# Three cross-attention rounds over a long context, then a residual MLP

A Trainium2 kernel in raw Bass, and a series of changes to it. Each change is traced through the code, then its result is given.

Each round runs attention for 8 batches of 7 query tiles (56 tiles of 128 rows) against a context of 1500 tokens, inside loops over the batch. The sync engine loads context, mask and weights; the Pool, scalar and vector engines normalise the first round's context and split fp32 operands into high and low parts; the tensor engine forms scores, transposes and products in PSUM. Scalar and vector engines compute the softmax, and `o_row`, which takes in `o_low`, holds a tile's output before it is turned through PSUM bank 7 into `qo`. Between rounds come the head projections and layer norms, and an MLP ends the kernel. Order between engines comes from counting semaphores with thresholds built from round, batch, tile and step, and from the `phase` barrier that four engines raise in `drain`.

## The inputs

The reference program's inputs, by name, type and shape:

~~~text
x: float32 [8, 56, 256]
ctx_2048: float32 [8, 1500, 256]
mask_BxS2_bf1: bool [8, 1500]
L0_xattn_Wq: float32 [256, 256]
L0_xattn_Wk: float32 [256, 256]
L0_xattn_Wv: float32 [256, 256]
L0_xattn_Wo: float32 [256, 256]
L0_xattn_ln_gamma: float32 [256]
L0_xattn_ln_beta: float32 [256]
L0_xattn_gate: float32 [1]
L1_xattn_ln1_scale: float32 [256]
L1_xattn_ln1_offset: float32 [256]
L1_xattn_wq1: float32 [256, 2048]
L1_xattn_bq1: float32 [2048]
L1_xattn_wk1: float32 [256, 2048]
L1_xattn_bk1: float32 [2048]
L1_xattn_wv1: float32 [256, 2048]
L1_xattn_bv1: float32 [2048]
L1_xattn_wo1: float32 [2048, 256]
L1_xattn_bo1: float32 [256]
L1_xattn_bias_k1: float32 [1, 1, 16, 128]
L1_xattn_bias_v1: float32 [1, 1, 16, 128]
L1_xattn_ln2_scale: float32 [256]
L1_xattn_ln2_offset: float32 [256]
L1_xattn_wq2: float32 [256, 2048]
L1_xattn_bq2: float32 [2048]
L1_xattn_wk2: float32 [256, 2048]
L1_xattn_bk2: float32 [2048]
L1_xattn_wv2: float32 [256, 2048]
L1_xattn_bv2: float32 [2048]
L1_xattn_wo2: float32 [2048, 256]
L1_xattn_bo2: float32 [256]
L1_xattn_bias_k2: float32 [1, 1, 16, 128]
L1_xattn_bias_v2: float32 [1, 1, 16, 128]
L1_xattn_ln_mlp_scale: float32 [256]
L1_xattn_ln_mlp_offset: float32 [256]
L1_xattn_w_fc1: float32 [256, 1024]
L1_xattn_b_fc1: float32 [1024]
L1_xattn_w_fc2: float32 [1024, 256]
L1_xattn_b_fc2: float32 [256]
~~~

## The kernel

This version passes the check below. Parts that the changes do not touch are left out, as marked.

~~~python
from contextlib import ExitStack
import concourse.bass as bass
from concourse import mybir
F32 = mybir.dt.float32
F32R = mybir.dt.float32r
U8 = mybir.dt.uint8
ALU = mybir.AluOpType
ACT = mybir.ActivationFunctionType
AX = mybir.AxisListType
P = 128
B = 8
TQ = 56
D = 256
DH = D // P
S = 1500
H = 16
HD0 = D // H
K = 128
NQ = B * TQ
ROWS = H * TQ
TILES = ROWS // P
GT = B * TILES
CH = -(-S // P)
TAIL = S - (CH - 1) * P
SB = S // 3
GRP = CH // 3
F = 1024
EPS = 1e-5
PAD = P
QBUF = [t % 2 if t < TILES - 1 else 2 for t in range(TILES)]
HPC = P // HD0
def build(nc, io):
    with ExitStack() as ctx:
        def sb(name, shape, dt=F32):
            return ctx.enter_context(nc.sbuf_tensor(name, shape, dt))
        def sem(name):
            return ctx.enter_context(nc.semaphore(name))
        ps = ctx.enter_context(nc.psum_tensor("ps", [P, 8, 512], F32))
# ... lines 39 to 50 left out
        AR = 6144
        ar = sb("ar", [P, AR])
        RR = 7936
# ... lines 54 to 68 left out
        def at(t, off, *shape):
            n = 1
            for s in shape:
                n *= s
            v = t[:, off:off + n]
            if len(shape) == 2:
                v = v.rearrange("p (a b) -> p a b", b=shape[1])
            if len(shape) == 3:
                v = v.rearrange("p (a b c) -> p a b c", b=shape[1], c=shape[2])
            return v
# ... lines 79 to 115 left out
        NV = 0
        V = {}
# ... lines 118 to 142 left out
        LN_V = 12
        N_CONST = 20
# ... lines 145 to 149 left out
        def f(v):
            return v.bitcast(F32)
        def wait_apart(eng, semaphore, value):
            value = value if isinstance(value, int) else eng.to_reg(value)
            eng.wait_ge(s["phase"], 4)
            eng.wait_ge(semaphore, value)
        def drain(eng, k):
            eng.drain().then_inc(s["phase"], 1)
            eng.wait_ge(s["phase"], 4 * k)
        A_BASE = {1: 0, 2: 32}
        O_BASE = {1: 16, 2: 48}
        O_BASE_I = {O_BASE[1]: 1, O_BASE[2]: 2}
        M_BASE = 64
        W1 = {("a", 1): ("wq1", "wk1"), ("a", 2): ("wq2", "wk2"), ("o", 1): ("wv1", "wo1"),
              ("o", 2): ("wv2", "wo2"), ("m", 0): ("fc1", "fc2")}
        SCALE = float(K) ** -0.5
        SCALE0 = float(HD0) ** -0.5
        def qo_tile(g):
            return qo[:, :, bass.ds(PAD + g * P, P)]
        def qo_head(h):
            v = qo[:, :, PAD:PAD + B * ROWS].rearrange("p e (b r) -> p e b r", b=B)
            return v[:, :, :, bass.ds(h * TQ, TQ)]
        @block.sync
        def _(sp):
            n_const = 0
            for name, dst in (("g0", V["g0"]), ("b0", V["b0"]), ("s1", V["s1"]), ("o1", V["o1"]),
# ... lines 176 to 178 left out
                              ("bv2", hb[:, 3, :])):
                sp.dma_start(dst, io[name]).then_inc(s["const_dma"], 16)
                n_const += 1
            sp.dma_start(gate_t[:, 0:1], io["gate"].partition_broadcast(P)).then_inc(s["const_dma"], 16)
            sp.dma_start(gam_b[:, :], io["g0row"].partition_broadcast(P)).then_inc(s["const_dma"], 16)
            sp.dma_start(bet_b[:, :], io["b0row"].partition_broadcast(P)).then_inc(s["const_dma"], 16)
            sp.dma_start(xt[:, :, :], io["xt"].rearrange("(e p) q -> p e q", p=P)).then_inc(s["const_dma"], 16)
            assert n_const + 4 == N_CONST
            sp.dma_start(at(ar, 0, 2, D), io["wq0t"].rearrange("(e p) q -> p e q", p=P)).then_inc(s["w0_in"], 16)
            sp.dma_start(at(ar, 512, 2, D), io["wk0"].rearrange("(e p) q -> p e q", p=P)).then_inc(s["w0_in"], 16)
            def load_context(r, b, nxt):
                bc = r * B + nxt
                src = io["ctx_t"][bass.ds(b, 1), :, :].rearrange("o (e p) t -> p (o e) t", p=P)
                body = io["ctx"][bass.ds(b, 1), 0:(CH - 1) * P, :].rearrange("o (c p) d -> p (o c) d", p=P)
                tail = io["ctx"][bass.ds(b, 1), (CH - 1) * P:S, :].rearrange("o p d -> p o d")
                wait_apart(sp, s["ct_hi"], 3 * bc)
                wait_apart(sp, s["ct_lo_v"], 2 * bc)
                wait_apart(sp, s["ct_lo_p"], bc)
                sp.dma_start(raw_t[:, :, :], src).then_inc(s["rawt_in"], 16)
                wait_apart(sp, s["cx_hi"], 3 * bc)
                wait_apart(sp, s["cx_lo"], 3 * bc)
                sp.dma_start(raw[:, 0:CH - 1, :], body).then_inc(s["raw_in"], 16)
                sp.dma_start(raw[0:TAIL, CH - 1:CH, :], tail).then_inc(s["raw_in"], 16)
            def token_stats(b):
                wait_apart(sp, s["stat_row"], b + 1)
                sp.dma_start(st_d, mv_row[:, :]).then_inc(s["stat_out"], 16)
                wait_apart(sp, s["stat_out"], 16 * (b + 1))
                flat = st_d.rearrange("c p -> (c p)")
                wait_apart(sp, s["at_p"], 4 * b)
                sp.dma_start(mu_b, flat[0:S].partition_broadcast(P)).then_inc(s["stat_in"], 16)
                sp.dma_start(rs_b, flat[CH * P:CH * P + S].partition_broadcast(P)).then_inc(s["stat_in"], 16)
            def load_mask(b):
                src = io["mask"][bass.ds(b, 1), :].rearrange("o t -> (o t)").partition_broadcast(P)
                if not isinstance(b, int):
                    wait_apart(sp, s["mask_ready"], b)
                sp.dma_start(mask_u8[:, :], src)\
                    .then_inc(s["mask_in"], 16)
            sp.wait_ge(s["seed"], 1)
            load_context(0, 0, 0)
            sp.wait_ge(s["phase"], 8)
            load_mask(0)
            token_stats(0)
            with sp.Fori(0, B - 1) as b:
                load_mask(b + 1)
                load_context(0, b + 1, b + 1)
                token_stats(b + 1)
            def step_weights(kind, i, n, base, slot, fresh):
                first, second = W1[(kind, i)]
                w0 = io[first].rearrange("(e p) k -> p e k", p=P)[:, :, bass.ds(n * P, P)]
                w1 = io[second][bass.ds(n * P, P), :]
                if kind == "a":
                    rows = [io[f"{name}{i}"].rearrange("h k -> (h k)")[bass.ds(n * P, P)].partition_broadcast(P)
                            for name in ("biask", "bk")]
                if not fresh:
                    wait_apart(sp, s["w_split"], 2 * base + 2 * n - 2)
                    if kind == "a":
                        wait_apart(sp, s["prod_ready"], A_BASE[i] // 2 + n - 1)
                sp.dma_start(w_raw[:, slot, 0:D].rearrange("p (e k) -> p e k", e=DH), w0)\
                    .then_inc(s[f"w_in{slot}"], 16)
                sp.dma_start(w_raw[:, slot, D:2 * D], w1).then_inc(s[f"w_in{slot}"], 16)
                if kind == "a":
                    for c in (0, 1):
                        sp.dma_start(dk_raw[:, slot, c * P:(c + 1) * P], rows[c]).then_inc(s[f"dk_in{slot}"], 16)
            def weights(kind, i, steps, base):
                for n in (0, 1):
                    step_weights(kind, i, n, base, n, True)
                with sp.Fori(1, steps // 2) as m:
                    for slot in (0, 1):
                        step_weights(kind, i, 2 * m + slot, base, slot, False)
            load_context(1, 0, 0)
            sp.wait_ge(s["phase"], 12)
            sp.dma_start(at(ar, 0, 2, D), io["wv0t"].rearrange("(e p) q -> p e q", p=P)).then_inc(s["w0_in"], 16)
            sp.dma_start(at(ar, 512, 2, D), io["wo0t"].rearrange("(e p) q -> p e q", p=P)).then_inc(s["w0_in"], 16)
            sp.wait_ge(s["phase"], 16)
            for i in (1, 2):
                for n, name in enumerate((f"bq{i}h", f"biask{i}", f"bk{i}")):
                    sp.dma_start(cb[:, n * P:(n + 1) * P], io[name]).then_inc(s["small_in"], 16)
                weights("a", i, H, A_BASE[i])
                sp.wait_ge(s["small_dve"], 6 * (i - 1) + 2)
                sp.dma_start(lb_d.rearrange("(b h q) -> h b q", b=B, h=H),
# ... lines 259 to 281 left out
        def _(pool):
# ... lines 283 to 297 left out
            def split0(base):
                pool.wait_ge(s["w0_in"], 32 * (base + 1))
                src = at(ar, 0, 4, D)
                hi = at(rr, W0_S, 4, 2 * D)[:, :, 0:D]
                lo = at(rr, W0_S, 4, 2 * D)[:, :, D:2 * D]
                pool.tensor_copy(hi, src).then_inc(s["w0_split"], 1)
                pool.wait_ge(s["w0_split"], 2 * base + 1)
                pool.tensor_tensor(lo, src, f(hi), ALU.subtract).then_inc(s["w0_split"], 1)
                pool.wait_ge(s["w0_split"], 2 * base + 2)
            split0(0)
# ... lines 308 to 314 left out
            def norm_context(b):
                wait_apart(pool, s["aggr_done"], b + 1)
                pool.tensor_scalar(mv[:, 1, :], mv[:, 1, :], EPS, None, ALU.add).then_inc(s["std_ready"], 1)
                pool.wait_ge(s["std_ready"], 2 * b + 1)
                pool.tensor_tensor(mv[:, 1, :], mv[:, 1, :], mhalf[:, :], ALU.pow).then_inc(s["std_ready"], 1)
                pool.wait_ge(s["stat_in"], 32 * (b + 1))
                pool.wait_ge(s["rawt_in"], 16 * (b + 1))
                for e in range(DH):
                    pool.tensor_tensor(raw_t[:, e, :], raw_t[:, e, :], mu_b, ALU.subtract).then_inc(s["at_p"], 1)
                for e in range(DH):
                    pool.wait_ge(s["at_p"], 4 * b + 1 + e)
                    pool.tensor_tensor(raw_t[:, e, :], raw_t[:, e, :], rs_b, ALU.mult).then_inc(s["at_p"], 1)
            def split_ct(r, b, g6):
                bc = r * B + b
                pool.wait_ge(s["ct_hi"], 3 * bc + 2)
                v = slice(SB, 2 * SB)
                pool.tensor_tensor(ct[:, 1, :, v], raw_t[:, :, v], f(ct[:, 0, :, v]), ALU.subtract)\
                    .then_inc(s["ct_lo_p"], 1)
            def split_cx(r, b):
                bc = r * B + b
                for k in range(3):
                    v = slice(GRP * k, GRP * (k + 1))
                    pool.wait_ge(s["cx_hi"], 3 * bc + k + 1)
                    pool.tensor_tensor(cx[:, v, D:2 * D], raw[:, v, :], f(cx[:, v, 0:D]), ALU.subtract)\
                        .then_inc(s["cx_lo"], 1)
            def run(r):
                if r == 0:
                    norm_context(0)
                split_ct(r, 0, None)
                split_cx(r, 0)
                with pool.Fori(0, B - 1) as b:
                    if r == 0:
                        norm_context(b + 1)
                    split_ct(r, b + 1, None)
                    split_cx(r, b + 1)
            def step_splits(kind, i, steps, base):
                def step(n, slot, first):
                    pool.wait_ge(s[f"w_in{slot}"], 16 * base + 16 * n + (32 if slot == 0 else 16))
                    if not first:
                        wait_apart(pool, s["m2"], M2_0 + base + n - 1)
                    pool.tensor_copy(w_s[:, 2 * slot, :], w_raw[:, slot, :]).then_inc(s["w_split"], 1)
                    pool.wait_ge(s["w_split"], 2 * base + 2 * n + 1)
                    pool.tensor_tensor(w_s[:, 2 * slot + 1, :], w_raw[:, slot, :], f(w_s[:, 2 * slot, :]),
                                       ALU.subtract).then_inc(s["w_split"], 1)
                    if kind == "a":
                        pool.wait_ge(s[f"dk_in{slot}"], 16 * A_BASE[i] // 2 + 16 * n + (32 if slot == 0 else 16))
                        if not first:
                            pool.wait_ge(s["prod_ready"], A_BASE[i] // 2 + n - 1)
                        pool.tensor_tensor(dk[:, slot, :], dk_raw[:, slot, 0:P], dk_raw[:, slot, P:2 * P],
                                           ALU.subtract).then_inc(s["dk_ready"], 1)
# ... lines 365 to 390 left out
        def three(eng, out, w_hi, w_lo, x_hi, x_lo, start, stop):
            eng.matmul(out, w_hi, x_hi, start=start, stop=False, skip_group_check=True)
            eng.matmul(out, w_hi, x_lo, start=False, stop=False, skip_group_check=True)
            return eng.matmul(out, w_lo, x_hi, start=False, stop=stop, skip_group_check=True)
        @block.tensor
        def _(pe):
# ... lines 397 to 421 left out
            def scores(r, b, t, g, j):
# ... lines 423 to 430 left out
                if t == 0:
                    pe.wait_ge(s["ct_hi"], 3 * bc + j + 1)
                    if j == 1:
                        pe.wait_ge(s["ct_lo_p"], bc + 1)
                    else:
                        pe.wait_ge(s["ct_lo_v"], 2 * bc + 1 + j // 2)
                v = slice(SB * j, SB * (j + 1))
                q = QBUF[t]
# ... lines 439 to 442 left out
            def transposes(r, g, k):
                gg = r * GT + g
                if k == 0:
                    pe.wait_ge(s["exp_done"], gg + 1)
                for c in range(GRP * k, GRP * (k + 1)):
                    mm = pe.transpose(ps[:, 3 + k, (c % GRP) * P:(c % GRP) * P + P], prob[:, c * P:(c + 1) * P],
                                      ident[:, :])
                mm.then_inc(s["tr"], 1)
            def turn_output(r, g):
                n = r * (GT + 1) + g + 1
                pe.wait_ge(s["o_ready"], n + 1)
                pe.wait_ge(s["o_back"], n)
                for e in range(DH):
                    mm = pe.transpose(ps[:, 7, e * P:(e + 1) * P], o_row[:, e * P:(e + 1) * P], ident[:, :])
                mm.then_inc(s["o_t"], 1)
            def turn_stats(b, outputs):
                pe.wait_ge(s["std_ready"], 2 * b + 2)
                pe.wait_ge(s["o_back"], outputs)
                pe.transpose(ps[0:2 * CH, 7, 256:256 + P], mv[:, :, :].rearrange("p a c -> p (a c)"), ident[:, :])\
                    .then_inc(s["stat_t"], 1)
            def weighted(r, b, t, g):
                gg, bc = r * GT + g, r * B + b
                pe.wait_ge(s["o_ready"], r * (GT + 1) + g + 1)
                for c in range(CH):
                    n = P if c < CH - 1 else TAIL
                    if c % GRP == 0:
                        pe.wait_ge(s["p_hi"], 3 * gg + c // GRP + 1)
                        pe.wait_ge(s["p_lo"], 3 * gg + c // GRP + 1)
                        if t == 0:
                            pe.wait_ge(s["cx_hi"], 3 * bc + c // GRP + 1)
                            pe.wait_ge(s["cx_lo"], 3 * bc + c // GRP + 1)
                    pe.matmul(ps[:, 6, :], pt[0:n, 0, c, :], cx[0:n, c, :], start=c == 0, stop=False,
                              skip_group_check=True)
# ... lines 476 to 478 left out
            def batch(r, b, last):
                for t in range(TILES):
                    g = TILES * b + t
                    nb, nt = (b, t + 1) if t < TILES - 1 else (b + 1, 0)
                    for k in range(3):
                        if not (last and t == TILES - 1):
                            scores(r, nb, nt, g + 1, k)
                        transposes(r, g, k)
                    if r == 0 and t == 4 and not last:
                        turn_stats(b + 1, r * (GT + 1) + g)
                    turn_output(r, g - 1)
                    weighted(r, b, t, g)
            def run(r):
                if r == 0:
                    turn_stats(0, 0)
                for j in range(3):
                    scores(r, 0, 0, 0, j)
                if r == 0:
                    pe.wait_ge(s["stat_row"], 1)
                with pe.Fori(0, B - 1) as b:
                    batch(r, b, False)
                batch(r, B - 1, True)
                turn_output(r, GT - 1)
# ... lines 502 to 525 left out
            def norm(n):
                for e in range(DH):
                    mm = pe.matmul(ps[:, 0, 0:NQ], mean_w[:, :], xt[:, e, :], start=e == 0, stop=e == DH - 1)
                mm.then_inc(s["ln_pe"], 1)
                pe.wait_ge(s["ln_dve"], LN_V * n + 2)
                for e in range(DH):
                    mm = pe.matmul(ps[:, 1, 0:NQ], mean_w[:, :], sq[:, e, :], start=e == 0, stop=e == DH - 1)
                mm.then_inc(s["ln_pe"], 1)
                pe.wait_ge(s["h_split"], 2 + 2 * (n + 1))
            def first_product(kind, base, n, slot, fresh):
                pe.wait_ge(s["w_split"], 2 * base + 2 * n + 2)
                if not fresh:
                    pe.wait_ge(s["h1_lo"], 4 + base + n - 1)
# ... lines 539 to 555 left out
            def second_product(kind, i, base, n, slot, first, last, fresh):
                pe.wait_ge(s["h1_lo"], 4 + base + n + 1)
                w = w_s[:, 2 * slot:2 * slot + 2, D:2 * D]
                if kind == "a" and not fresh:
                    pe.wait_ge(s["qe_act"], H * i + n - 1)
                    pe.wait_ge(s["qe_dve"], H * i + n - 1)
                for e in range(DH):
                    out = ps[:, 2 + 2 * slot + e, 0:NQ] if kind == "a" else ps[:, 6 + e, 0:NQ]
                    mm = three(pe, out, w[:, 0, e * P:e * P + P], w[:, 1, e * P:e * P + P], h1[:, 2 * slot, :],
                               h1[:, 2 * slot + 1, :], kind == "a" or first, kind == "a" or last)
                mm.then_inc(s["m2"], 1)
            def products(kind, i, steps, base):
                def pair(m, first, last):
                    for slot in (0, 1):
                        n = 2 * m + slot
                        if not (last and slot):
                            first_product(kind, base, n + 1, 1 - slot, first and slot == 0)
                        second_product(kind, i, base, n, slot, first and slot == 0, last and slot == 1, first)
                first_product(kind, base, 0, 0, True)
                pair(0, True, False)
                with pe.Fori(1, steps // 2 - 1) as m:
                    pair(m, False, False)
                pair(steps // 2 - 1, False, True)
            for i in (1, 2):
                norm(i - 1)
                products("a", i, H, A_BASE[i])
                pe.wait_ge(s["u_ready"], H * i)
                pe.wait_ge(s["qe_act"], H * i + H)
                pe.wait_ge(s["qe_dve"], H * i + H)
# ... lines 585 to 588 left out
                pe.transpose(ps[:, 3, 0:GT], tiles_row[:, :], ident[0:GT, 0:GT]).then_inc(s["small_pe"], 1)
                drain(pe, 3 * i + 2)
                run(i)
                drain(pe, 3 * i + 3)
                pe.transpose(ps[0:GT, 2, 0:P], pbq[:, :], ident[:, :]).then_inc(s["small_pe"], 1)
                pe.wait_ge(s["small_dve"], 6 * (i - 1) + 5)
                pe.wait_ge(s["small_dve"], 6 * (i - 1) + 6)
                products("o", i, H, O_BASE[i])
                drain(pe, 3 * i + 4)
            norm(2)
            products("m", 0, F // P, M_BASE)
            drain(pe, 11)
        @block.scalar
        def _(act):
            act.wait_ge(s["const_dma"], 16 * N_CONST)
            act.activation(gate_t[:, 1:2], gate_t[:, 0:1], ACT.Tanh).then_inc(s["gate_ready"], 1)
            drain(act, 1)
            act.activation(at(rr, X0, 2, DH * NQ)[:, 0, :], xt[:, :, :].rearrange("p e q -> p (e q)"), ACT.Copy)\
                .then_inc(s["h_split"], 1)
            for jc in (0, 1):
                act.wait_ge(s["m1"], jc + 1)
                act.activation(at(rr, QT0, 4, NQ)[:, jc, :], ps[:, jc, 0:NQ], ACT.Copy, scale=SCALE0)\
                    .then_inc(s["h1_hi"], 1)
            def q_back(h, bank, scale, done):
                dst = qo_head(h)[:, 0, :, :]
                wait_apart(act, s["m2"], done)
                act.activation(dst, ps[:, bank, 0:NQ].rearrange("p (b q) -> p b q", b=B), ACT.Copy, scale=scale)\
                    .then_inc(s["qe_act"], 1)
            for h in range(H):
                q_back(h, 2 + 2 * (h % 2), 1.0, h + 1)
            drain(act, 2)
            def split_ct(r, b):
                bc = r * B + b
                if r == 0:
                    act.wait_ge(s["at_ready"], 2 * bc + 2)
                else:
                    act.wait_ge(s["rawt_in"], 16 * (bc + 1))
                for j in range(3):
                    v = slice(SB * j, SB * (j + 1))
                    if not isinstance(b, int):
                        act.wait_ge(s["scores"], r * 3 * GT + 3 * TILES * b - 2 + j)
                    act.activation(ct[:, 0, :, v], raw_t[:, :, v], ACT.Copy).then_inc(s["ct_hi"], 1)
            def split_cx(r, b):
                bc = r * B + b
                if r:
                    act.wait_ge(s["raw_in"], 32 * (bc + 1))
                act.wait_ge(s["pv"], r * GT + TILES * b)
                for k in range(3):
                    if r == 0:
                        act.wait_ge(s["a_ready"], 3 * bc + k + 1)
                    v = slice(GRP * k, GRP * (k + 1))
                    act.activation(cx[:, v, 0:D], raw[:, v, :], ACT.Copy).then_inc(s["cx_hi"], 1)
            def split_q(r, t, g):
                src = qo_tile(g)
                if not isinstance(g, int) or g >= 2:
                    wait_apart(act, s["scores"], 3 * (r * GT + g - 1))
                act.activation(qt[:, 2 * QBUF[t], :, :], src, ACT.Copy).then_inc(s["q_hi"], 1)
            def softmax(r, g):
                gg = r * GT + g
                logit = lbq[:, bass.ds(g, 1)]
                act.wait_ge(s["rinv_ready"], gg)
                wait_apart(act, s["neg_ready"], gg + 1)
                if r:
                    act.activation(extra[:, :], logit, ACT.Exp, bias=negm[:, :])\
                        .then_inc(s["extra_exp"], 1)
                    act.wait_ge(s["tr"], 3 * gg)
                    src = ps[:, 0:3, 0:SB]
                else:
                    src = prob[:, 0:S].rearrange("p (j t) -> p j t", j=3)
                act.activation(prob[:, 0:S].rearrange("p (j t) -> p j t", j=3), src, ACT.Exp,
                               bias=negm[:, :], accum_out=rowsum[:, :]).then_inc(s["exp_done"], 1)
            def turn_output(r, g, stats_of=None):
                n = r * (GT + 1) + g + 1
                if stats_of is not None:
                    act.wait_ge(s["o_t"], n + 1)
                    turn_stats(stats_of)
                dst = qo_tile(g)
                wait_apart(act, s["o_t"], n + 1)
                act.activation(dst,
                               ps[:, 7, 0:D].rearrange("p (e r) -> p e r", e=DH), ACT.Copy).then_inc(s["o_back"], 1)
            def turn_stats(b):
                act.wait_ge(s["stat_t"], b + 1)
                act.wait_ge(s["stat_out"], 16 * b)
                act.activation(mv_row[:, :], ps[0:2 * CH, 7, 256:256 + P], ACT.Copy).then_inc(s["stat_row"], 1)
            def batch(r, b, last):
                for t in range(TILES):
                    g = TILES * b + t
                    gg = r * GT + g
                    for k in range(3):
                        act.wait_ge(s["tr"], 3 * gg + k + 1)
# ... lines 679 to 681 left out
                    if not (last and t >= TILES - 2):
                        split_q(r, (t + 2) % TILES, g + 2)
                    turn_output(r, g - 1, b + 1 if r == 0 and t == 4 and not last else None)
                    if not (last and t == TILES - 1):
                        softmax(r, g + 1)
                    if t == 5 and not last:
                        split_ct(r, b + 1)
                    act.wait_ge(s["pv"], gg + 1)
                    act.wait_ge(s["rinv_ready"], gg + 1)
                    act.wait_ge(s["o_ready"], r * (GT + 1) + g + 1)
                    act.activation(o_low[:, :], ps[:, 6, D:2 * D], ACT.Copy, scale=rinv[:, :])\
                        .then_inc(s["o_low_ready"], 1)
                    if t == 6 and not last:
                        split_cx(r, b + 1)
            def run(r):
                split_q(r, 0, 0)
                split_q(r, 1, 1)
                if r == 0:
                    turn_stats(0)
                split_ct(r, 0)
                softmax(r, 0)
                split_cx(r, 0)
                with act.Fori(0, B - 1) as b:
                    batch(r, b, False)
                batch(r, B - 1, True)
                turn_output(r, GT - 1)
            def split_heads(i, n, slot, fresh):
                dst = at(rr, X0, 2, DH * NQ)[:, 0, :] if i == 0 else oh[:, 2 * slot, :]
                src = qo_head(n)
                if not fresh:
                    wait_apart(act, s["m1"], (2 if i == 0 else M1_0 + O_BASE[i]) + n - (0 if i == 0 else 1))
                act.activation(dst.rearrange("p (e b q) -> p e b q", e=DH, b=B), src, ACT.Copy)\
                    .then_inc(s["oh_hi"], 1)
            run(0)
            drain(act, 3)
            for h in range(H):
                split_heads(0, h, 0, h == 0)
            for jc in (0, 1):
                act.wait_ge(s["m1"], 2 + HPC * (jc + 1))
                act.activation(at(rr, QT0, 4, NQ)[:, jc, :], ps[:, jc, 0:NQ], ACT.Copy).then_inc(s["h1_hi"], 1)
            drain(act, 4)
            def norm(n):
                act.wait_ge(s["ln_dve"], LN_V * n + 3)
                act.activation(dev, var, ACT.Sqrt).then_inc(s["ln_act"], 1)
                act.wait_ge(s["ln_dve"], LN_V * n + 12)
                act.activation(hs[:, 0, :, :], ht, ACT.Copy).then_inc(s["h_split"], 1)
            def first_split(kind, i, base, n, slot, fresh):
                src = ps[:, slot, 0:NQ]
                if kind == "m":
                    if not fresh:
                        act.wait_ge(s["h1_lo"], 4 + base + n - 1)
                    col = V["bf1"][:, bass.ds(n, 1)]
                    wait_apart(act, s["m1"], M1_0 + base + n + 1)
                    act.activation(g32[:, slot, :], src, ACT.Gelu, bias=col)\
                        .then_inc(s["h1_hi"], 1)
                else:
                    if not fresh:
                        act.wait_ge(s["m2"], M2_0 + base + n - 1)
                    col = hb[:, 2 * (i - 1) + (kind == "o"), bass.ds(n, 1)]
                    wait_apart(act, s["m1"], M1_0 + base + n + 1)
                    act.activation(h1[:, 2 * slot, :], src, ACT.Identity, bias=col).then_inc(s["h1_hi"], 1)
            def products(kind, i, steps, base):
                def pair(m, first, last):
                    for slot in (0, 1):
                        n = 2 * m + slot
                        if kind == "o" and not last:
                            split_heads(i, n + 2, slot, False)
                        if not (last and slot):
                            first_split(kind, i, base, n + 1, 1 - slot, first and slot == 0)
                        if kind == "a":
                            q_back(n, 2 + 2 * slot, SCALE, M2_0 + base + n + 1)
# ... lines 753 to 772 left out
        def _(dve):
# ... lines 774 to 786 left out
            def q_back(h, bank, scale):
                dve.tensor_scalar(qo_head(h)[:, 1, :, :], ps[:, bank, 0:NQ].rearrange("p (b q) -> p b q", b=B),
                                  scale, None, ALU.mult).then_inc(s["qe_dve"], 1)
# ... lines 790 to 793 left out
            def load_stats(b, c0, c1):
                if c0 == 0:
                    dve.wait_ge(s["raw_in"], 32 * (b + 1))
                    dve.wait_ge(s["stat_t"], b)
                for c in range(c0, c1):
                    ins = dve.bn_stats(bn[:, c, :], raw[:, c, :])
                if c1 == CH:
                    ins.then_inc(s["bn_done"], 1)
                    wait_apart(dve, s["bn_done"], b + 1)
                    for c in range(CH):
                        ins = dve.bn_aggr(mv[:, :, c], bn[:, c, :])
                    ins.then_inc(s["aggr_done"], 1)
# ... lines 806 to 817 left out
            def norm_transposed(b):
                for e in range(DH):
                    dve.wait_ge(s["at_p"], 4 * b + 3 + e)
                    dve.tensor_scalar(raw_t[:, e, :], raw_t[:, e, :], V["g0"][:, e:e + 1], V["b0"][:, e:e + 1],
                                      ALU.mult, ALU.add).then_inc(s["at_ready"], 1)
            def mask_bias(b):
                dve.wait_ge(s["mask_in"], 16 * (b + 1))
                dve.tensor_scalar(mask_b, mask_u8[:, :], -1.0, 3e38, ALU.add, ALU.mult).then_inc(s["mask_ready"], 1)
                dve.wait_ge(s["mask_ready"], b + 1)
            def split_ct(r, b):
                bc = r * B + b
                for j in (0, 2):
                    v = slice(SB * j, SB * (j + 1))
                    dve.wait_ge(s["ct_hi"], 3 * bc + j + 1)
                    dve.tensor_tensor(ct[:, 1, :, v], raw_t[:, :, v], f(ct[:, 0, :, v]), ALU.subtract)\
                        .then_inc(s["ct_lo_v"], 1)
            def split_q(r, t, g):
                gg = r * GT + g
                dve.wait_ge(s["q_hi"], gg + 1)
                q = QBUF[t]
                dve.tensor_tensor(qt[:, 2 * q + 1, :, :], qo_tile(g), f(qt[:, 2 * q, :, :]), ALU.subtract)\
                    .then_inc(s["q_lo"], 1)
            def row_max(r, g, j):
                gg = r * GT + g
                dve.wait_ge(s["scores"], 3 * gg + j + 1)
                if r == 0:
                    v = prob[:, SB * j:SB * (j + 1)]
                    if not isinstance(g, int) or g:
                        dve.wait_ge(s["tr"], 3 * gg - 2 + j)
                    dve.tensor_tensor(v, ps[:, j, 0:SB], mask_b[:, SB * j:SB * (j + 1)], ALU.add)\
# ... lines 848 to 851 left out
                    dve.tensor_reduce(mx4[:, j:j + 1], ps[:, j, 0:SB], AX.X, ALU.max).then_inc(s["red"], 1)
            def neg_max(r, g):
                gg = r * GT + g
                n = 3
                if r == 0:
                    dve.wait_ge(s["sum_ready"], 3 * gg + 3)
                else:
                    n = 4
                    dve.tensor_copy(mx4[:, 3:4], lbq[:, bass.ds(g, 1)]).then_inc(s["sum_ready"], 1)
                    dve.wait_ge(s["sum_ready"], SUM0 + 2 * (gg - GT) + 1)
                    dve.wait_ge(s["red"], 3 * gg + 3)
                dve.tensor_reduce(negm[:, :], mx4[:, 0:n], AX.X, ALU.max, negate=True).then_inc(s["neg_ready"], 1)
            def sums(r, g):
                gg = r * GT + g
                dve.wait_ge(s["exp_done"], gg + 1)
                dve.wait_ge(s["o_ready"], r * (GT + 1) + g + 1)
                if r == 0:
                    dve.reciprocal(rinv[:, :], rowsum[:, :]).then_inc(s["rinv_ready"], 1)
                else:
                    dve.tensor_tensor(total[:, :], rowsum[:, :], extra[:, :], ALU.add).then_inc(s["sum_ready"], 1)
                    dve.wait_ge(s["sum_ready"], SUM0 + 2 * (gg - GT) + 2)
                    dve.reciprocal(rinv[:, :], total[:, :]).then_inc(s["pb_ready"], 1)
                    dve.wait_ge(s["pb_ready"], gg - GT + 1)
                    dve.tensor_tensor(pbq[:, bass.ds(g, 1)], extra[:, :], rinv[:, :], ALU.mult)\
                        .then_inc(s["rinv_ready"], 1)
            def low_probs(r, g, k):
                gg = r * GT + g
                dve.wait_ge(s["p_hi"], 3 * gg + k + 1)
                v = slice(GRP * k, GRP * (k + 1))
                dve.tensor_tensor(pt[:, 1, v, :], ps[:, 3 + k, :].rearrange("p (c q) -> p c q", q=P),
                                  f(pt[:, 0, v, :]), ALU.subtract).then_inc(s["p_lo"], 1)
            def batch(r, b, last):
                for t in range(TILES):
# ... lines 885 to 905 left out
                    dve.wait_ge(s["rinv_ready"], gg + 1)
                    dve.wait_ge(s["o_t"], r * (GT + 1) + g + 1)
                    dve.scalar_tensor_tensor(out=o_row[:, :], in0=ps[:, 6, 0:D], scalar=rinv[:, :], in1=o_low[:, :],
                                             op0=ALU.mult, op1=ALU.add).then_inc(s["o_ready"], 1)
                    if not end:
                        sums(r, g + 1)
                    if r == 0 and not last and t >= 4:
                        norm_tokens(b + 1, t - 4)
            def run(r):
                dve.memset(prob[:, S:CH * P], 0.0)
                dve.memset(o_row[:, :], 0.0).then_inc(s["o_ready"], 1)
                split_q(r, 0, 0)
                split_q(r, 1, 1)
                if r == 0:
                    load_stats(0, 0, CH)
                    norm_transposed(0)
                    for k in range(3):
                        norm_tokens(0, k)
                    mask_bias(0)
                split_ct(r, 0)
                for k in range(3):
                    row_max(r, 0, k)
                neg_max(r, 0)
                sums(r, 0)
                with dve.Fori(0, B - 1) as b:
                    batch(r, b, False)
                batch(r, B - 1, True)
            def split_heads(i, n, slot):
                dve.wait_ge(s["oh_hi"], H * i + n + 1)
                v = at(rr, X0, 2, DH * NQ)[:, 0:2, :] if i == 0 else oh[:, 2 * slot:2 * slot + 2, :]
                v = v.rearrange("p s (e b q) -> p s e b q", e=DH, b=B)
                for e in range(DH):
                    ins = dve.tensor_tensor(v[:, 1, e, :, :], qo_head(n)[:, e, :, :], f(v[:, 0, e, :, :]), ALU.subtract)
                ins.then_inc(s["oh_lo"], 1)
# ... lines 940 to 952 left out
            def norm(n, scale, offset):
                k = [LN_V * n]
                def link(ins):
                    k[0] += 1
                    ins.then_inc(s["ln_dve"], 1)
                def settled():
                    dve.wait_ge(s["ln_dve"], k[0])
                dve.wait_ge(s["ln_pe"], 2 * n + 1)
                dve.tensor_tensor(xc, xt[:, :, :], ps[:, 0:1, 0:NQ].to_broadcast([P, DH, NQ]), ALU.subtract)\
                    .then_inc(s["ln_dve"], 1)
                k[0] += 1
                settled()
                link(dve.tensor_tensor(sq, xc, xc, ALU.mult))
                dve.wait_ge(s["ln_pe"], 2 * n + 2)
                link(dve.tensor_scalar(var, ps[:, 1, 0:NQ], EPS, None, ALU.add))
                dve.wait_ge(s["ln_act"], n + 1)
                link(dve.reciprocal(dev, dev))
                settled()
                link(dve.tensor_tensor(tmp, dev, dev, ALU.mult))
                settled()
                link(dve.tensor_tensor(tmp, tmp, var, ALU.mult))
                settled()
                link(dve.tensor_scalar(tmp, tmp, -0.5, 1.5, ALU.mult, ALU.add))
                settled()
                link(dve.tensor_tensor(dev, dev, tmp, ALU.mult))
                settled()
                for e in range(DH):
                    link(dve.tensor_tensor(ht[:, e, :], xc[:, e, :], dev, ALU.mult))
                settled()
                for e in range(DH):
                    link(dve.tensor_scalar(ht[:, e, :], ht[:, e, :], scale[:, e:e + 1], offset[:, e:e + 1],
                                           ALU.mult, ALU.add))
                assert k[0] == LN_V * (n + 1)
                dve.wait_ge(s["h_split"], 2 + 2 * n + 1)
                dve.tensor_tensor(hs[:, 1, :, :], ht, f(hs[:, 0, :, :]), ALU.subtract).then_inc(s["h_split"], 1)
            def first_split(kind, i, base, n, slot, fresh):
                dve.wait_ge(s["h1_hi"], 4 + base + n + 1)
                if kind == "m":
                    if not fresh:
                        dve.wait_ge(s["m2"], M2_0 + base + n - 1)
                    dve.tensor_copy(h1[:, 2 * slot, :], g32[:, slot, :]).then_inc(s["gelu_done"], 1)
                    dve.wait_ge(s["gelu_done"], n + 1)
                    dve.tensor_tensor(h1[:, 2 * slot + 1, :], g32[:, slot, :], f(h1[:, 2 * slot, :]), ALU.subtract)\
                        .then_inc(s["h1_lo"], 1)
                else:
                    col = hb[:, 2 * (i - 1) + (kind == "o"), bass.ds(n, 1)]
                    dve.scalar_tensor_tensor(out=h1[:, 2 * slot + 1, :], in0=ps[:, slot, 0:NQ], scalar=col,
                                             in1=f(h1[:, 2 * slot, :]), op0=ALU.add, op1=ALU.subtract)\
                        .then_inc(s["h1_lo"], 1)
            def extra_key(i, n, slot):
                j = A_BASE[i] // 2 + n
                dve.wait_ge(s["dk_ready"], j + 1)
                if not isinstance(j, int) or j:
                    dve.wait_ge(s["u_ready"], j)
                dve.tensor_tensor(dk_prod, w_raw[:, slot, 0:D].rearrange("p (e k) -> p e k", e=DH),
                                  dk[:, slot:slot + 1, :].to_broadcast([P, DH, P]), ALU.mult).then_inc(s["prod_ready"], 1)
                dve.wait_ge(s["prod_ready"], j + 1)
                dve.tensor_reduce(u_k[:, :, bass.ds(n, 1)], dk_prod, AX.X, ALU.add).then_inc(s["u_ready"], 1)
            def extra_value(i, n, slot, fresh):
                if not fresh:
                    dve.wait_ge(s["m1"], M1_0 + O_BASE[i] + n - 1)
                dve.tensor_scalar(dv_m[0:80, slot, :], dvr[:, :], hsel[0:80, bass.ds(n, 1)], None, ALU.mult)\
                    .then_inc(s["dv_ready"], 1)
            def products(kind, i, steps, base):
                def pair(m, first, last):
                    for slot in (0, 1):
                        n = 2 * m + slot
                        if kind == "o" and not last:
                            split_heads(i, n + 2, slot)
# ... lines 1022 to 1037 left out
            def add_output(bias, base, steps):
                dve.wait_ge(s["m2"], M2_0 + base + steps)
                for e in range(DH):
                    dve.scalar_tensor_tensor(out=xt[:, e, :], in0=ps[:, 6 + e, 0:NQ], scalar=bias[:, e:e + 1],
                                             in1=xt[:, e, :], op0=ALU.add, op1=ALU.add).then_inc(s["x_ready"], 1)
# ... lines 1043 to 1089 left out
def kernel(**inputs):
# ... lines 1091 to 1095 left out
    def cols(a, n):
        return np.ascontiguousarray(a.reshape(n, -1).T)
# ... lines 1098 to 1129 left out
    for name, a in arrays.items():
        io[name] = nc.dram_tensor(f"in_{name}", a.shape, mybir.dt.from_np(a.dtype), kind="ExternalInput").ap()
    io["out"] = nc.dram_tensor("out_yt", (D, NQ), F32, kind="ExternalOutput").ap()
    io["lb_d"] = nc.dram_tensor("lb_scratch", (B * ROWS,), F32).ap()
    io["pb_d"] = nc.dram_tensor("pb_scratch", (B * ROWS,), F32).ap()
    io["st_d"] = nc.dram_tensor("stat_scratch", (2 * CH, P), F32).ap()
# ... lines 1136 to 1139 left out
~~~

## The check

Each version is built for the chip and then run in the instruction-level simulator with its race detector on. The run must end, and the outputs must be finite and agree with the reference within bounds. A version can fail by a data race (a PSUM bank conflict among them), a semaphore race, a deadlock, NaN or inf, wrong values, a read of memory that it has not written, or a refusal by the build. The simulator fills memory that was never written with NaN and refuses most reads of bytes that still belong to an earlier tile.

## Change 1, to the kernel above

~~~diff
--- before.py
+++ after.py
@@ -191,26 +191,26 @@
                 src = io["ctx_t"][bass.ds(b, 1), :, :].rearrange("o (e p) t -> p (o e) t", p=P)
                 body = io["ctx"][bass.ds(b, 1), 0:(CH - 1) * P, :].rearrange("o (c p) d -> p (o c) d", p=P)
                 tail = io["ctx"][bass.ds(b, 1), (CH - 1) * P:S, :].rearrange("o p d -> p o d")
-                wait_apart(sp, s["ct_hi"], 3 * bc)
-                wait_apart(sp, s["ct_lo_v"], 2 * bc)
-                wait_apart(sp, s["ct_lo_p"], bc)
+                sp.wait_ge(s["ct_hi"], 3 * bc)
+                sp.wait_ge(s["ct_lo_v"], 2 * bc)
+                sp.wait_ge(s["ct_lo_p"], bc)
                 sp.dma_start(raw_t[:, :, :], src).then_inc(s["rawt_in"], 16)
-                wait_apart(sp, s["cx_hi"], 3 * bc)
-                wait_apart(sp, s["cx_lo"], 3 * bc)
+                sp.wait_ge(s["cx_hi"], 3 * bc)
+                sp.wait_ge(s["cx_lo"], 3 * bc)
                 sp.dma_start(raw[:, 0:CH - 1, :], body).then_inc(s["raw_in"], 16)
                 sp.dma_start(raw[0:TAIL, CH - 1:CH, :], tail).then_inc(s["raw_in"], 16)
             def token_stats(b):
-                wait_apart(sp, s["stat_row"], b + 1)
+                sp.wait_ge(s["stat_row"], b + 1)
                 sp.dma_start(st_d, mv_row[:, :]).then_inc(s["stat_out"], 16)
-                wait_apart(sp, s["stat_out"], 16 * (b + 1))
+                sp.wait_ge(s["stat_out"], 16 * (b + 1))
                 flat = st_d.rearrange("c p -> (c p)")
-                wait_apart(sp, s["at_p"], 4 * b)
+                sp.wait_ge(s["at_p"], 4 * b)
                 sp.dma_start(mu_b, flat[0:S].partition_broadcast(P)).then_inc(s["stat_in"], 16)
                 sp.dma_start(rs_b, flat[CH * P:CH * P + S].partition_broadcast(P)).then_inc(s["stat_in"], 16)
             def load_mask(b):
                 src = io["mask"][bass.ds(b, 1), :].rearrange("o t -> (o t)").partition_broadcast(P)
                 if not isinstance(b, int):
-                    wait_apart(sp, s["mask_ready"], b)
+                    sp.wait_ge(s["mask_ready"], b)
                 sp.dma_start(mask_u8[:, :], src)\
                     .then_inc(s["mask_in"], 16)
             sp.wait_ge(s["seed"], 1)
@@ -230,9 +230,9 @@
                     rows = [io[f"{name}{i}"].rearrange("h k -> (h k)")[bass.ds(n * P, P)].partition_broadcast(P)
                             for name in ("biask", "bk")]
                 if not fresh:
-                    wait_apart(sp, s["w_split"], 2 * base + 2 * n - 2)
+                    sp.wait_ge(s["w_split"], 2 * base + 2 * n - 2)
                     if kind == "a":
-                        wait_apart(sp, s["prod_ready"], A_BASE[i] // 2 + n - 1)
+                        sp.wait_ge(s["prod_ready"], A_BASE[i] // 2 + n - 1)
                 sp.dma_start(w_raw[:, slot, 0:D].rearrange("p (e k) -> p e k", e=DH), w0)\
                     .then_inc(s[f"w_in{slot}"], 16)
                 sp.dma_start(w_raw[:, slot, D:2 * D], w1).then_inc(s[f"w_in{slot}"], 16)
@@ -660,7 +660,6 @@
             def turn_output(r, g, stats_of=None):
                 n = r * (GT + 1) + g + 1
                 if stats_of is not None:
-                    act.wait_ge(s["o_t"], n + 1)
                     turn_stats(stats_of)
                 dst = qo_tile(g)
                 wait_apart(act, s["o_t"], n + 1)
@@ -694,10 +693,10 @@
                     if t == 6 and not last:
                         split_cx(r, b + 1)
             def run(r):
+                if r == 0:
+                    turn_stats(0)
                 split_q(r, 0, 0)
                 split_q(r, 1, 1)
-                if r == 0:
-                    turn_stats(0)
                 split_ct(r, 0)
                 softmax(r, 0)
                 split_cx(r, 0)
@@ -864,7 +863,6 @@
             def sums(r, g):
                 gg = r * GT + g
                 dve.wait_ge(s["exp_done"], gg + 1)
-                dve.wait_ge(s["o_ready"], r * (GT + 1) + g + 1)
                 if r == 0:
                     dve.reciprocal(rinv[:, :], rowsum[:, :]).then_inc(s["rinv_ready"], 1)
                 else:
@@ -1002,8 +1000,6 @@
             def extra_key(i, n, slot):
                 j = A_BASE[i] // 2 + n
                 dve.wait_ge(s["dk_ready"], j + 1)
-                if not isinstance(j, int) or j:
-                    dve.wait_ge(s["u_ready"], j)
                 dve.tensor_tensor(dk_prod, w_raw[:, slot, 0:D].rearrange("p (e k) -> p e k", e=DH),
                                   dk[:, slot:slot + 1, :].to_broadcast([P, DH, P]), ALU.mult).then_inc(s["prod_ready"], 1)
                 dve.wait_ge(s["prod_ready"], j + 1)
~~~

Plain `sp.wait_ge` replaces the sync engine's `wait_apart` calls, `turn_stats(0)` moves ahead of both `split_q` calls on the scalar engine, and waits on `o_t`, `o_ready` and `u_ready` are dropped. Two things are to be checked: whether `stat_t` can reach 1 before the scalar engine has incremented `q_hi`, and whether the scalar read of bank 7 in `turn_stats` stays apart from the transposes of `turn_output`.

On the scalar engine `run(0)` now begins with `turn_stats(0)`, whose first line waits for `stat_t` at 1. Both `split_q` calls, which raise `q_hi` to 1 and 2, are issued behind it. The tensor engine first raises `stat_t` in `turn_stats(0, 0)`, after `pe.wait_ge(s["std_ready"], 2 * b + 2)`, a threshold of 2. Pool raises `std_ready` in `norm_context(0)`, after `aggr_done` at 1. The vector engine raises `aggr_done` in `load_stats(0, 0, CH)`, but its `run` calls `split_q(r, 0, 0)` first, and that waits for `q_hi` at 1. So scalar waits for tensor, tensor for Pool, Pool for vector and vector for scalar, all four counts at 0.

In bank 7, at `t == 4`, nothing now keeps the scalar read in `turn_stats` behind the transposes of `turn_output`. The lost waits also free `reciprocal` to overwrite `rinv`, and `extra_key` to overwrite `dk_prod`, while an earlier vector operation may still read them. These three faults lie in the tile loop or in later projections, so the circle at the head of `run(0)` stops the program first.

Verdict: it deadlocks.

Result: the version deadlocked.

~~~text
DeadlockException: Deadlock detected!
simulate(): machine quiescent with 9 timeline(s) still parked — deadlock:
  Core 0: ACT waits for PE, PE waits for PL, PL waits for DVE, DVE waits for ACT.
  The program has branches, so an instruction said to be still to come may never run.
  Core 0: ACT is stuck at I-5492 (EventSemaphore, just before kernel.py:671): stat_t (Sem121) is 0 and must be >= 1. PE I-1235 (Matmult, kernel.py:461) would add 1, but comes 1 instruction after I-1234, where PE is stuck; 1 more instruction would add to it.
  Core 0: PE is stuck at I-1234 (EventSemaphore, just before kernel.py:461): std_ready (Sem120) is 0 and must be >= 2. PL I-580 (TensorScalarPtr, kernel.py:317) would add 1, but PL is stuck at it; 3 more instructions would add to it.
[cut]
~~~

## Change 2, to the kernel above

~~~diff
--- before.py
+++ after.py
@@ -864,7 +864,6 @@
             def sums(r, g):
                 gg = r * GT + g
                 dve.wait_ge(s["exp_done"], gg + 1)
-                dve.wait_ge(s["o_ready"], r * (GT + 1) + g + 1)
                 if r == 0:
                     dve.reciprocal(rinv[:, :], rowsum[:, :]).then_inc(s["rinv_ready"], 1)
                 else:
~~~

The vector engine's `sums` no longer waits on `o_ready` before it goes on to overwrite `rinv`. Two things are to be checked: whether the preceding `scalar_tensor_tensor` into `o_row` has finished reading `rinv` before the next `reciprocal` writes it, and whether the scalar engine's activation into `o_low`, which takes `rinv` as its scale, is ordered before that same write.

In each tile the vector engine issues the `scalar_tensor_tensor` with `scalar=rinv[:, :]`, which adds one to `o_ready`, and then, `if not end`, `sums(r, g + 1)`, which in round 0 writes `rinv` by `reciprocal`. For `sums(0, 1)` the dropped threshold is 2: one count from the `memset` of `o_row` and one from tile 0's `scalar_tensor_tensor`, so it stood for the end of that read.

What remains is `exp_done` at 2, raised by `softmax(0, 1)`. The scalar engine issues that ahead of tile 0's `o_low` activation, whose result the `scalar_tensor_tensor` takes as `in1`. The count can therefore be complete before the vector read has begun. Only queue order is left, and the Trainium skill's VectorE page calls the drain after an operation a start-to-start gap, not a data-visibility fence.

The scalar read of `rinv` feeds that same `scalar_tensor_tensor` through `o_low`, so it belongs ahead of the vector read and is not what decides. The vector engine's own read of `rinv` and the next `reciprocal` into it have no semaphore between them: a data race at the first tile change.

Verdict: it fails with a data race.

Result: the version failed with a data race.

~~~text
RaceCondition: Single-core race (core 0)
WRITE(rinv) without proper synchronization with prior op READ(rinv) which is DVE instruction #99, but this WRITE is only synchronized with DVE instructions through #97.
Prior Instruction I-7850 : DVE TensorScalarPtr wait:S[o_t]>=R[DVE_tmp_7788] out=[dt.float32@o_row_set:[[256, 128], [1, 256]]] in=[dt.float32@ps_set+3072:[[4096, 128], [1, 256]], dt.float32@rinv_set:[[1, 128], [1, 1]], dt.float32@o_low_set:[[256, 128], [1, 256]]] op0=AluOpType.mult reverse0=False op1=AluOpType.add reverse1=False apply_transpose=False is_tensor_scalar_addr=False is_scalar_tensor_tensor=True is_tensor_tensor_scan=False negate_second_output=False  update:S[o_ready]++1
[cut]
~~~

## Change 3, to the kernel above

~~~diff
--- before.py
+++ after.py
@@ -208,10 +208,8 @@
                 sp.dma_start(mu_b, flat[0:S].partition_broadcast(P)).then_inc(s["stat_in"], 16)
                 sp.dma_start(rs_b, flat[CH * P:CH * P + S].partition_broadcast(P)).then_inc(s["stat_in"], 16)
             def load_mask(b):
-                src = io["mask"][bass.ds(b, 1), :].rearrange("o t -> (o t)").partition_broadcast(P)
-                if not isinstance(b, int):
-                    wait_apart(sp, s["mask_ready"], b)
-                sp.dma_start(mask_u8[:, :], src)\
+                sp.wait_ge(s["mask_ready"], b)
+                sp.dma_start(mask_u8[:, :], io["mask"][bass.ds(b, 1), :].rearrange("o t -> (o t)").partition_broadcast(P))\
                     .then_inc(s["mask_in"], 16)
             sp.wait_ge(s["seed"], 1)
             load_context(0, 0, 0)
~~~

`load_mask` now waits on `mask_ready` with a plain `sp.wait_ge` for every `b`, including the integer 0, and builds the mask source inside the `dma_start` call after that wait. Two things are to be checked: whether a loop-valued `mask_ready` wait directly before a DMA with a loop-dependent source builds and holds the right threshold, and whether `mask_u8` is rewritten only after `mask_bias` has read it.

The language lowers an expression of a loop variable to register operations, and the printed kernel already relies on it: `pool.wait_ge(s["ct_hi"], 3 * bc + 2)` is a plain wait called with `b + 1` inside `pool.Fori`. In `load_mask(b + 1)` the threshold `b + 1` runs from 1 to 7, and for the integer 0 it is 0 and met at once. The source offset `bass.ds(b, 1)` uses the same trip's value, so building it after the wait changes no address. By the Trainium skill's DMA page a semaphore wait happens on the issuing sequencer before dispatch. The lost `phase` threshold of 4 lies under the 8 that `sp.wait_ge(s["phase"], 8)` has passed before `load_mask(0)`.

`mask_bias(b)` reads `mask_u8` in one `tensor_scalar`, whose completion adds one to `mask_ready`. A count of `b + 1` therefore means that batches 0 to `b` have been read, and the load for batch `b + 1` follows that count. In turn `mask_bias` waits for `mask_in` at `16 * (b + 1)`, and each load adds 16. The buffer is never overwritten early, and the threshold in the loop is the one it had.

Verdict: it passes the check.

Result: the version passed the check.

## Change 4, to the kernel above

~~~diff
--- before.py
+++ after.py
@@ -210,7 +210,7 @@
             def load_mask(b):
                 src = io["mask"][bass.ds(b, 1), :].rearrange("o t -> (o t)").partition_broadcast(P)
                 if not isinstance(b, int):
-                    wait_apart(sp, s["mask_ready"], b)
+                    sp.wait_ge(s["mask_ready"], b)
                 sp.dma_start(mask_u8[:, :], src)\
                     .then_inc(s["mask_in"], 16)
             sp.wait_ge(s["seed"], 1)
@@ -230,9 +230,9 @@
                     rows = [io[f"{name}{i}"].rearrange("h k -> (h k)")[bass.ds(n * P, P)].partition_broadcast(P)
                             for name in ("biask", "bk")]
                 if not fresh:
-                    wait_apart(sp, s["w_split"], 2 * base + 2 * n - 2)
+                    sp.wait_ge(s["w_split"], 2 * base + 2 * n - 2)
                     if kind == "a":
-                        wait_apart(sp, s["prod_ready"], A_BASE[i] // 2 + n - 1)
+                        sp.wait_ge(s["prod_ready"], A_BASE[i] // 2 + n - 1)
                 sp.dma_start(w_raw[:, slot, 0:D].rearrange("p (e k) -> p e k", e=DH), w0)\
                     .then_inc(s[f"w_in{slot}"], 16)
                 sp.dma_start(w_raw[:, slot, D:2 * D], w1).then_inc(s[f"w_in{slot}"], 16)
~~~

In `load_mask` and `step_weights` the sync engine now waits with plain `sp.wait_ge` on `mask_ready`, `w_split` and `prod_ready`, without the `phase` wait and `to_reg` of `wait_apart`. Two things are to be checked: whether `phase` has already reached 4 wherever these waits run, and whether each loop-valued wait, placed before a DMA with a loop-dependent source, builds and keeps its threshold.

`load_mask(0)` stands behind `sp.wait_ge(s["phase"], 8)`, and `weights("a", i, H, A_BASE[i])` behind `sp.wait_ge(s["phase"], 16)`. `drain` only adds to `phase`, so the 4 that `wait_apart` asked for is long passed on the sync engine, and nothing is lost with it.

The thresholds are expressions of a loop variable, which the language lowers to register operations; `pool.wait_ge(s["ct_hi"], 3 * bc + 2)` is already such a plain wait inside `pool.Fori`. By the Trainium skill's DMA page the issuing sequencer waits before it dispatches, so the source's own `bass.ds(n * P, P)` does not disturb the wait. The counts still fit. Pool adds two to `w_split` per step, so `2 * base + 2 * n - 2` means that steps 0 to `n - 2` have been split, and step `n - 2` is the last user of the slot; for `n` = 2 and a `base` of 0 it is 2. `extra_key` adds one to `prod_ready` per step, so `A_BASE[i] // 2 + n - 1` covers its read of `w_raw` at step `n - 2` and, through its wait on `dk_ready`, Pool's read of `dk_raw`. For the mask, `b + 1` counts `mask_bias` of batches 0 to `b`. Every buffer is reloaded after its last reader.

Verdict: it passes the check.

Result: the version passed the check.
